# Batched transformer block: full attention, windowed-attention layers and gated MLP

A Trainium2 kernel in raw Bass, and a series of changes to it. Each change is traced through the code, then its result is given.

Five engine programs run side by side and meet only through counting semaphores; `Signal.at(turn, n)` gives the count `turn * per + n + raised` for a batch or layer. For each batch element, `middle_part` finishes a full attention, and `layer_part` then runs twice: query, key and value projections in eight jobs, 32 windowed-attention steps, an output projection, a layer norm and a gated MLP. In a step the Scalar engine's `exps` fills one of four `p_win` slots, Pool scales that slot in place, PE transposes it through PSUM bank 4, and `values` multiplies the transposed weights by `v_win` into bank 5. Between these pieces each compute engine advances a generator, `aside`, which carries work for the next batch element. PSUM is one buffer `ps` of eight banks shared by every phase, so the waits must order each bank's readers against its next writer.

## The inputs

The reference program's inputs, by name, type and shape:

~~~text
L0_attn_x: float32 [8, 1024, 128]
L0_attn_time_decay: float32 [128]
L0_attn_time_first: float32 [128]
L0_attn_time_shift: float32 [1, 1, 128]
L0_attn_Wk: float32 [128, 128]
L0_attn_Wv: float32 [128, 128]
L0_attn_Wr: float32 [128, 128]
L0_attn_Wck: float32 [512, 128]
L0_attn_Wcv: float32 [128, 512]
L0_attn_Wcr: float32 [128, 128]
L0_attn_ln1_w: float32 [128]
L0_attn_ln1_b: float32 [128]
L0_attn_ln2_w: float32 [128]
L0_attn_ln2_b: float32 [128]
L0_ffn_cn_w1: float32 [128, 128]
L0_ffn_cn_b1: float32 [128]
L0_ffn_cn_w2: float32 [128, 64]
L0_ffn_cn_b2: float32 [64]
L0_ffn_cn_w3: float32 [64, 32]
L0_ffn_cn_b3: float32 [32]
L0_ffn_cn_w4: float32 [32, 1]
L0_ffn_cn_b4: float32 [1]
L0_ffn_gc_w1: float32 [128, 64]
L0_ffn_gc_b1: float32 [64]
L0_ffn_gc_w2: float32 [64, 32]
L0_ffn_gc_b2: float32 [32]
L0_ffn_gc_w3: float32 [32, 1]
L0_ffn_gc_b3: float32 [1]
L0_ffn_adaptive_range: float32 [1]
L1_attn_wavelengths: float32 [128]
L1_attn_phase_bias: float32 [128]
L1_attn_Wq: float32 [128, 128]
L1_attn_bq: float32 [128]
L1_attn_Wk: float32 [128, 128]
L1_attn_bk: float32 [128]
L1_attn_Wv: float32 [128, 128]
L1_attn_bv: float32 [128]
L1_attn_Wo: float32 [128, 128]
L1_attn_bo: float32 [128]
L1_ffn_wqkv: float32 [2, 128, 1536]
L1_ffn_q_scale: float32 [2, 64]
L1_ffn_k_scale: float32 [2, 64]
L1_ffn_wo: float32 [2, 512, 128]
L1_ffn_ln_g: float32 [2, 128]
L1_ffn_ln_b: float32 [2, 128]
L1_ffn_w1: float32 [2, 128, 682]
L1_ffn_b1: float32 [2, 682]
L1_ffn_w2: float32 [2, 341, 128]
L1_ffn_b2: float32 [2, 128]
~~~

## The kernel

This version passes the check below. Parts that the changes do not touch are left out, as marked.

~~~python
from contextlib import ExitStack
import numpy as np
import concourse.bass as bass
from concourse import mybir
from concourse.alu_op_type import AluOpType as ALU
F32 = mybir.dt.float32
BF16 = mybir.dt.bfloat16
ACT = mybir.ActivationFunctionType
AX = mybir.AxisListType.X
B, T, D = 8, 1024, 128
P = 128
NT = T // P
HALF = 512
LAYERS = 2
HEADS, DH, WIN = 8, 64, 64
INNER = HEADS * DH
PAIRS = HEADS // 2
HID = int(D * 4 * 2 / 3)
CHUNKS = [(0, 128), (128, 128), (256, HID - 256)]
KEYS = P + WIN
EPS = 1e-5
QK_SCALE = 8.0
CYCLES = 3
FF = 4 * D
TWO_PI = 6.283185307179586
# ... lines 26 to 28 left out
ROUND = 12582912.0
PI_IN = float(np.nextafter(np.float32(np.pi), np.float32(0)))
FRONT = {}
# ... lines 32 to 38 left out
FRONT_COLS = _at
VEC = {n: i for i, n in enumerate(
    ["ln1_w", "ln1_b", "ln2_w", "ln2_b", "ts", "u", "cn_b1", "cn_b2", "cn_b3", "cn_b4",
     "gc_b1", "gc_b2", "gc_b3", "ar", "wave", "phase", "bq", "bk", "bv", "bo"])}
CST = {n: i for i, n in enumerate(["eps", "eps_sq", "tiny", "ln_1024", "half_pi"])}
DER = {n: i for i, n in enumerate(
    ["neg_ts", "one_plus_ts", "one_minus_ts", "half_gc_b3", "half_cn_b4", "ar7", "ar3",
     "inv_wave", "theta_q0", "theta_k0", "wave_eps", "half_u"])}
LVEC = {n: i for i, n in enumerate(
    ["qs", "qs_r", "ks", "ks_r", "ln_g", "ln_b", "b1a0", "b1a1", "b1a2", "b1g0", "b1g1", "b1g2", "b2"])}
C_ID, C_TW, C_PAIR, C_HEAD = slice(0, 128), slice(128, 256), slice(256, 384), slice(384, 386)
C_CST = 386
CONST_COLS = C_CST + len(CST)
WQK_COLS = 4 * PAIRS * P
LAYER_COLS = WQK_COLS + INNER + PAIRS * D
MLP_COLS = 2 * HID + len(CHUNKS) * D
class Signal:
    def __init__(self, ctx, nc, name, per, raised=0):
        self.sem = ctx.enter_context(nc.semaphore(name))
        self.per = per
        self.raised = raised
    def at(self, turn, n):
        return turn * self.per + n + self.raised
def build(nc, x_d, front_d, vec_d, layer_d, mlp_d, lvec_d, const_d, table_d, mask_d, out_d):
    ctx = ExitStack()
    with ctx:
        def sb(name, shape, dt=F32):
            return ctx.enter_context(nc.sbuf_tensor(name, shape, dt))
# ... lines 67 to 81 left out
        def w(name, rows=P):
            return front[0:rows, FRONT[name]]
        def v(name, rows=P):
            return vec[0:rows, VEC[name]:VEC[name] + 1]
        def dv(name):
            return der[:, DER[name]:DER[name] + 1]
        def cst(name):
            return const[:, C_CST + CST[name]:C_CST + CST[name] + 1]
        def lv(name, rows=P):
            return lvec[0:rows, LVEC[name]:LVEC[name] + 1]
# ... lines 92 to 114 left out
        def as_t(a):
            return a[:, 0:T].rearrange("p (n d) -> p n d", n=NT)
# ... lines 117 to 120 left out
        def cut(cols):
            at[0] += cols
            return work[:, at[0] - cols:at[0]]
# ... lines 124 to 153 left out
        ps = ctx.enter_context(nc.psum_tensor("ps", [P, 8, HALF], F32))
        def both(n):
            return ps[:, n:n + 2, :]
        def flat(a):
            return a[:, :, :].rearrange("p (c n) d -> p c (n d)", c=2)
        def halves(a):
            return a.rearrange("p (c n) -> p c n", c=2)
        def sig(name, per=1, raised=0):
            return Signal(ctx, nc, name, per, raised)
# ... lines 163 to 196 left out
        pv_ps, pv_r, pv_sb = sig("pv_ps", NT), sig("pv_r", NT), sig("pv_sb", NT)
        at_ps, at_sb, ao_ps, ao_sb = sig("at_ps"), sig("at_sb"), sig("ao_ps"), sig("ao_sb")
        gate1, prod1, prod1_ps, out_done = sig("gate1"), sig("prod1", 2), sig("prod1_ps"), sig("out_done", raised=1)
        UNITS = 2 * len(CHUNKS)
        JOBS = PAIRS * 2
        STEPS = PAIRS * NT
        TURN = 3
        LAG = TURN + 1
        STEP_SLOTS = (0, 2, 4, 6, 7)
        TAIL_SLOTS = 4 + UNITS
        shifted, copied, copied2 = sig("shifted"), sig("copied"), sig("copied2")
        qk4_ps, vw_ps, vw_sb = sig("qk4_ps", 4 * JOBS), sig("vw_ps", NT), sig("vw_sb", NT)
        sq_sb, norm_ps, norm_ln, norm_ex = sig("sq_sb", 2 * JOBS), sig("norm_ps", JOBS), sig("norm_ln", JOBS), sig("norm_ex", JOBS)
        qn_ln, qn_ex, qn_cl = sig("qn_ln", JOBS), sig("qn_ex"), sig("qn_cl")
        rotated, q_sum, k_sum, k_done = sig("rotated", 4 * JOBS), sig("q_sum", JOBS), sig("k_sum", JOBS), sig("k_done", JOBS)
        s_ps, s_top, s_neg, p_sb = sig("s_ps", STEPS), sig("s_top", STEPS), sig("s_neg", STEPS), sig("p_sb", STEPS)
        pt_ps = sig("pt_ps", STEPS)
        pt_sb = [sig("pt_sb_act", STEPS // 2), sig("pt_sb_dve", STEPS // 2)]
        p_den, p_norm = sig("p_den", STEPS), sig("p_norm", STEPS)
        o_ps, o_sb = sig("o_ps", STEPS), sig("o_sb", STEPS)
        wo_ps, y_mid = sig("wo_ps", raised=1), sig("y_mid")
        shifted2, lnl_tp, lnl_stats, lnl_mv, lnl_log, lnl_rstd = (
            sig("shifted2"), sig("lnl_tp"), sig("lnl_stats"), sig("lnl_mv"), sig("lnl_log"), sig("lnl_rstd"))
        lnl_t, lnl_ps, lnl_c = sig("lnl_t"), sig("lnl_ps"), sig("lnl_c")
        up_ps, gelu_sb, up_sb = sig("up_ps", UNITS), sig("gelu_sb", UNITS), sig("up_sb", UNITS)
        down_ps, y_done = sig("down_ps"), sig("y_done", raised=1)
        block = ctx.enter_context(nc.Block())
        @block.sync
        def _(sp):
            sp.dma_start(front[:, :], front_d).then_inc(w_in.sem, 16)
            sp.dma_start(vec[:, :], vec_d).then_inc(w_in.sem, 16)
            sp.dma_start(const[:, :], const_d).then_inc(w_in.sem, 16)
            sp.dma_start(table[:, :, :], table_d).then_inc(w_in.sem, 16)
            sp.dma_start(work[:, 0:P + 2 * KEYS], mask_d).then_inc(w_in.sem, 16)
            def tokens(a, b):
                return a[b].rearrange("(n p) c -> p n c", p=P)
            def batch(b, more):
                if more:
                    sp.wait_ge(x_mid_done.sem, x_mid_done.at(b, 1))
                    sp.dma_start(x_in[:, :, :], tokens(x_d, b + 1)).then_inc(x_loaded.sem, 16)
                for l in range(LAYERS):
                    li = b * LAYERS + l
                    sp.wait_ge(wo_ps.sem, wo_ps.at(li, 0))
                    sp.dma_start(layer_w[:, :], layer_d[l]).then_inc(lw_loaded.sem, 16)
                    sp.wait_ge(y_done.sem, y_done.at(li, 0))
                    sp.dma_start(mlp_w[:, :], mlp_d[l]).then_inc(mlp_loaded.sem, 16)
                    sp.dma_start(lvec[:, :], lvec_d[l]).then_inc(mlp_loaded.sem, 16)
                sp.wait_ge(out_done.sem, out_done.at(b, 1))
                sp.dma_start(tokens(out_d, b), out_tt).then_inc(out_sent.sem, 16)
            sp.dma_start(x_in[:, :, :], tokens(x_d, 0)).then_inc(x_loaded.sem, 16)
            with sp.Fori(0, B - 1) as b:
                batch(b, True)
            batch(B - 1, False)
            sp.wait_ge(out_sent.sem, out_sent.at(B, 0))
        @block.tensor
        def _(pe):
            mm = nc.tensor.matmul
            def two(bank, lhsT, rhs, rows=P, start=True, stop=True):
                for c in range(2):
                    last = mm(ps[0:rows, bank + c, :], lhsT, rhs[:, c * HALF:(c + 1) * HALF], start=start, stop=stop)
                return last
            def turn8(bank, tiles):
                for i in range(NT):
                    last = nc.tensor.transpose(ps[:, bank + i // 4, (i % 4) * P:(i % 4 + 1) * P], tiles(i), ident)
                return last
# ... lines 262 to 374 left out
            def finish(bn):
                pe.wait_ge(prod1.sem, prod1.at(bn, 0))
                turn8(4, lambda i: s_att[:, i * P:(i + 1) * P]).then_inc(prod1_ps.sem, 1)
            def similarities(b, after):
                pe.wait_ge(trig.sem, trig.at(b, 4))
                for n in range(2 * NT):
                    c, kt = n // NT, n % NT
                    if n == 2:
                        pe.wait_ge(y_done.sem, y_done.at(b * LAYERS, 0))
                    if n == NT and after:
                        finish(b)
# ... lines 386 to 391 left out
            def middle_part(b, aside):
                pe.wait_ge(va_sb.sem, va_sb.at(b, 1))
                pe.wait_ge(out_done.sem, out_done.at(b, 0))
                for m in range(NT):
                    pe.wait_ge(sim_exp.sem, sim_exp.at(b, NT if m < NT // 2 else 2 * NT))
                    if m >= 2:
                        pe.wait_ge(pv_sb.sem, pv_sb.at(b, m - 1))
                    for kt in range(NT):
                        last = mm(ps[:, 4 + m % 2, 0:D + 1], p_att[:, kt, m * P:(m + 1) * P], v_att[:, kt, :],
                                  start=(kt == 0), stop=(kt == NT - 1))
                    last.then_inc(pv_ps.sem, 1)
                    next(aside, None)
                pe.wait_ge(pv_sb.sem, pv_sb.at(b, NT))
                turn8(0, lambda i: o_tt[:, i, :]).then_inc(at_ps.sem, 1)
                pe.wait_ge(at_sb.sem, at_sb.at(b, 1))
                two(4, w("ao"), att_c).then_inc(ao_ps.sem, 1)
            def layer_part(li, b, l, aside):
                wqk = layer_w[:, 0:WQK_COLS].rearrange("p (k h d) -> p k h d", k=4, h=PAIRS)
                wv = layer_w[:, WQK_COLS:WQK_COLS + INNER]
                wo = layer_w[:, WQK_COLS + INNER:].rearrange("p (h d) -> p h d", h=PAIRS)
                w1 = mlp_w[:, 0:2 * HID]
                w2 = mlp_w[:, 2 * HID:].rearrange("p (j d) -> p j d", j=len(CHUNKS))
                pe.wait_ge(lw_loaded.sem, lw_loaded.at(li, 16))
                pe.wait_ge(y_done.sem, y_done.at(li, 0))
                pe.wait_ge(shifted.sem, shifted.at(li, 1))
                pe.wait_ge(copied.sem, copied.at(li, 1))
                for i in range(JOBS + 1):
                    hp, c = i // 2, i % 2
                    if i < JOBS:
                        cols = h_s[:, c * HALF:(c + 1) * HALF]
                        for kind in range(4):
                            if kind == 3:
                                if i >= 2:
                                    pe.wait_ge(qn_ln.sem, qn_ln.at(li, i - 1))
                                if i == 1:
                                    pe.wait_ge(vw_sb.sem, vw_sb.at(li, 1))
                                if i == 0 and l == 0:
                                    pe.wait_ge(ao_sb.sem, ao_sb.at(b, 1))
                                mm(ps[:, 4, :], h_s[:, i * P:(i + 1) * P], wv, start=True, stop=True).then_inc(vw_ps.sem, 1)
                            if i and kind % 2:
                                pe.wait_ge(rotated.sem, rotated.at(li, 4 * (i - 1) + kind + 1))
                            elif i:
                                pe.wait_ge(sq_sb.sem, sq_sb.at(li, 2 * (i - 1) + kind // 2 + 1))
                            mm(ps[:, kind, :], wqk[:, kind, hp, :], cols, start=True, stop=True).then_inc(qk4_ps.sem, 1)
                        next(aside, None)
                    if i:
                        pe.wait_ge(sq_sb.sem, sq_sb.at(li, 2 * i))
                        if i >= 2:
                            pe.wait_ge(norm_ln.sem, norm_ln.at(li, i - 1))
                        mm(ps[:, 5, :], pair_ones, squares[:, (i - 1) % 2, 1, :], start=True, stop=True)
                        pe.wait_ge(vw_sb.sem, vw_sb.at(li, min(i + 1, JOBS)))
                        if i == JOBS:
                            pe.wait_ge(qn_ln.sem, qn_ln.at(li, i - 1))
                        for t in range(4):
                            last = mm(ps[:, 4, 2 * t:2 * t + 2], squares[:, (i - 1) % 2, 0, t * P:(t + 1) * P], head_ones,
# ... lines 447 to 449 left out
                def scores(n):
                    hp, m = n // NT, n % NT
                    bank = 2 * (n % 2)
                    if m == 0:
                        pe.wait_ge(k_done.sem, k_done.at(li, 2 * hp + 2))
                        pe.wait_ge(q_sum.sem, q_sum.at(li, 2 * hp + 2))
                    if n == 0:
                        pe.wait_ge(sq_sb.sem, sq_sb.at(li, 2 * JOBS))
                        pe.wait_ge(rotated.sem, rotated.at(li, 4 * JOBS))
                    if n >= 2:
                        pe.wait_ge(p_sb.sem, p_sb.at(li, n - 1))
                    for e in range(2):
                        mm(ps[:, bank + e, 0:KEYS], ident16, first_mask if m == 0 else band_mask, start=True, stop=False)
                    for e in range(2):
                        rows = slice(e * DH, (e + 1) * DH)
                        last = mm(ps[:, bank + e, 0:KEYS], q_rot[rows, hp, m * P:(m + 1) * P],
                                  k_rot[rows, hp, m * P:m * P + KEYS], start=False, stop=True)
                    last.then_inc(s_ps.sem, 1)
                def turn_p(n):
                    m = n % NT
                    if n == 0:
                        pe.wait_ge(qn_ln.sem, qn_ln.at(li, JOBS))
                        pe.wait_ge(norm_ln.sem, norm_ln.at(li, JOBS))
                    pe.wait_ge(p_norm.sem, p_norm.at(li, n + 1))
                    if n:
                        pe.wait_ge(pt_sb[(n - 1) % 2].sem, pt_sb[(n - 1) % 2].at(li, (n - 1) // 2 + 1))
                    for e in range(2):
                        for ch in range(2):
                            if m or ch:
                                last = nc.tensor.transpose(ps[:, 4, (2 * e + ch) * P:(2 * e + ch + 1) * P],
                                                           p_win[:, n % 4, e, ch * P:(ch + 1) * P], ident)
                    last.then_inc(pt_ps.sem, 1)
                def values(n):
                    hp, m = n // NT, n % NT
                    pe.wait_ge(pt_sb[n % 2].sem, pt_sb[n % 2].at(li, n // 2 + 1))
                    if n:
                        pe.wait_ge(o_sb.sem, o_sb.at(li, n))
                    for e in range(2):
                        for ch in range(2):
                            if m or ch:
                                last = mm(ps[e * DH:(e + 1) * DH, 5, 0:P], v_win[:, m - 1 + ch, 2 * hp + e, :],
                                          pt_win[:, n % 3, e, ch, :], start=(ch == 0 or m == 0), stop=(ch == 1))
                    last.then_inc(o_ps.sem, 1)
                for n in range(STEPS + LAG):
                    if n < STEPS:
                        scores(n)
                    if TURN <= n < STEPS + TURN:
                        turn_p(n - TURN)
                    if n >= LAG:
                        values(n - LAG)
                    if n % 8 in STEP_SLOTS:
                        next(aside, None)
                pe.wait_ge(o_sb.sem, o_sb.at(li, STEPS))
                for c in range(2):
                    for hp in range(PAIRS):
                        last = mm(ps[:, c, :], wo[:, hp, :], ff[:, hp, c * HALF:(c + 1) * HALF],
                                  start=(hp == 0), stop=(hp == PAIRS - 1))
                last.then_inc(wo_ps.sem, 1)
                next(aside, None)
                pe.wait_ge(shifted2.sem, shifted2.at(li, 1))
                pe.wait_ge(copied2.sem, copied2.at(li, 1))
                turn8(2, lambda i: h_s[:, i * P:(i + 1) * P]).then_inc(lnl_tp.sem, 1)
                next(aside, None)
                pe.wait_ge(lnl_t.sem, lnl_t.at(li, 1))
                turn8(4, lambda i: ln_t[:, i, :]).then_inc(lnl_ps.sem, 1)
                next(aside, None)
                pe.wait_ge(mlp_loaded.sem, mlp_loaded.at(li, 32))
                pe.wait_ge(lnl_c.sem, lnl_c.at(li, 1))
                for u in range(UNITS):
                    j, c = u // 2, u % 2
                    lo, n = CHUNKS[j]
                    if u >= 3:
                        pe.wait_ge(up_sb.sem, up_sb.at(li, u - 2))
                    for k, o in enumerate((lo, HID + lo)):
                        last = mm(ps[0:n, 2 * (u % 3) + k, :], w1[:, o:o + n], ln_c[:, c * HALF:(c + 1) * HALF], start=True, stop=True)
                    last.then_inc(up_ps.sem, 1)
                    next(aside, None)
                pe.wait_ge(up_sb.sem, up_sb.at(li, UNITS))
                for c in range(2):
                    for j, (lo, n) in enumerate(CHUNKS):
                        last = mm(ps[:, c, :], w2[0:n, j, :], ff[0:n, j, c * HALF:(c + 1) * HALF],
                                  start=(j == 0), stop=(j == len(CHUNKS) - 1))
                last.then_inc(down_ps.sem, 1)
                next(aside, None)
            def batch(b, aside):
                middle_part(b, aside)
                for l in range(LAYERS):
                    layer_part(b * LAYERS + l, b, l, aside)
                for _ in aside:
                    pass
            for _ in block0(0):
                pass
            similarities(0, after=False)
            with pe.Fori(0, B - 1) as b:
# ... lines 544 to 548 left out
        def _(act):
            fn = nc.scalar.activation
            act.wait_ge(ready0.sem, 1)
            def rsqrt_of(k, turn, have, log, out):
                act.wait_ge(have.sem, have.at(turn, 1))
                fn(log_a[:, k, :], mv[:, k, :, 1], ACT.Ln, bias=cst("eps")).then_inc(log.sem, 1)
                act.wait_ge(log.sem, log.at(turn, 1))
                fn(rstd[:, k, :], log_a[:, k, :], ACT.Exp, scale=-0.5).then_inc(out.sem, 1)
            def block0(b):
                yield
                act.wait_ge(ln0_mv.sem, ln0_mv.at(b, 1))
                fn(log_a[:, 0, :], mv[:, 0, :, 1], ACT.Ln, bias=cst("eps")).then_inc(ln0_logs.sem, 1)
                fn(log_b[:, :], mv[:, 0, :, 1], ACT.Ln, bias=cst("eps_sq"), scale=1.0 + EPS).then_inc(ln0_logs.sem, 1)
                act.wait_ge(ln0_logs.sem, ln0_logs.at(b, 1))
                fn(rstd[:, 0, :], log_a[:, 0, :], ACT.Exp, scale=-0.5).then_inc(ln0_rstd.sem, 1)
                yield
                yield
                act.wait_ge(ln0_logd.sem, ln0_logd.at(b, 1))
                fn(rstd2[:, :], log_b[:, :], ACT.Exp, scale=0.5).then_inc(ln0_rstd.sem, 1)
                for _ in range(4):
                    yield
                act.wait_ge(hn_ps.sem, hn_ps.at(b, 1))
                fn(halves(h_pad[:, 1:T + 1]), both(6), ACT.Identity, bias=v("ln1_b"), scale=v("ln1_w")).then_inc(h_c.sem, 1)
                for _ in range(5):
                    yield
# ... lines 574 to 667 left out
                fn(v_att[:, :, 0:D].rearrange("p (c n) d -> p c n d", c=2),
                   ps[:, 6:8, :].rearrange("p c (n d) -> p c n d", d=D), ACT.Copy).then_inc(va_sb.sem, 1)
                yield
                for n, (r, co) in enumerate([(k_c, e_a), (v_c, e_b)]):
                    act.wait_ge(reduced.sem, reduced.at(b, n + 1))
                    fn(co[:, :], r[:, :], ACT.Abs).then_inc(abs_s.sem, 1)
                    act.wait_ge(abs_s.sem, abs_s.at(b, n + 1))
                    fn(co[:, :], co[:, :], ACT.Sin, bias=cst("half_pi"), scale=-1.0).then_inc(trig.sem, 1)
                    fn(r[:, :], r[:, :], ACT.Sin).then_inc(trig.sem, 1)
                    yield
                    yield
            def finish(bn):
                act.wait_ge(y_done.sem, y_done.at(bn * LAYERS, 0))
                fn(gate_c, y[:, :], ACT.Tanh, scale=0.5).then_inc(gate1.sem, 1)
            def similarities(b, after):
                if after:
                    finish(b)
                for n in range(2 * NT):
                    c, kt = n // NT, n % NT
                    act.wait_ge(sim_ps.sem, sim_ps.at(b, n + 1))
                    fn(p_att[:, kt, c * HALF:(c + 1) * HALF], ps[:, (n + 2) % 4, :], ACT.Exp, scale=D ** -0.5).then_inc(sim_exp.sem, 1)
            def shift(li, b):
                act.wait_ge(y_in.sem, y_in.at(b, 1))
                act.wait_ge(y_done.sem, y_done.at(li, 0))
                fn(h_s[64:P, 1:T], y[64:P, 0:T - 1], ACT.Copy).then_inc(shifted.sem, 1)
            def middle_part(b, aside):
                shift(b * LAYERS, b)
                for m in range(NT):
                    next(aside, None)
                act.wait_ge(at_ps.sem, at_ps.at(b, 1))
                fn(halves(att_c), both(0), ACT.Identity, bias=v("bv")).then_inc(at_sb.sem, 1)
                act.wait_ge(ao_ps.sem, ao_ps.at(b, 1))
                fn(halves(s_att[:, :]), both(4), ACT.Identity, bias=v("bo")).then_inc(ao_sb.sem, 1)
            def layer_part(li, aside):
                for i in range(JOBS + 1):
                    if i < JOBS:
                        if i >= 2:
                            act.wait_ge(norm_ps.sem, norm_ps.at(li, i - 1))
                        for kind in range(2):
                            act.wait_ge(rotated.sem, rotated.at(li, 4 * i + 2 * kind + 1))
                            fn(squares[:, i % 2, kind, :], ps[:, 2 * kind, :], ACT.Square).then_inc(sq_sb.sem, 1)
                        act.wait_ge(vw_ps.sem, vw_ps.at(li, i + 1))
                        fn(v_win[:, i, :, :], ps[:, 4, :].rearrange("p (h d) -> p h d", h=HEADS), ACT.Copy).then_inc(vw_sb.sem, 1)
                        next(aside, None)
                    if i:
                        act.wait_ge(norm_ps.sem, norm_ps.at(li, i))
                        if i >= 3:
                            act.wait_ge(k_done.sem, k_done.at(li, i - 2))
                        fn(rn_k[:, (i - 1) % 2, :], ps[:, 5, :], ACT.Ln, bias=cst("tiny"), scale=2.0 ** 20).then_inc(norm_ln.sem, 1)
                        fn(rn_q[:, 8 * (i - 1):8 * i], ps[:, 4, 0:8], ACT.Ln, bias=cst("tiny"), scale=2.0 ** 20).then_inc(qn_ln.sem, 1)
                        act.wait_ge(norm_ln.sem, norm_ln.at(li, i))
                        fn(rn_k[:, (i - 1) % 2, :], rn_k[:, (i - 1) % 2, :], ACT.Exp, bias=cst("ln_1024"), scale=-0.5).then_inc(norm_ex.sem, 1)
                        next(aside, None)
                act.wait_ge(qn_ln.sem, qn_ln.at(li, JOBS))
                fn(rn_q[:, :], rn_q[:, :], ACT.Exp, bias=cst("ln_1024"), scale=-0.5).then_inc(qn_ex.sem, 1)
                def exps(n):
                    hp, m = n // NT, n % NT
                    if n >= 4:
                        act.wait_ge(pt_ps.sem, pt_ps.at(li, n - 3))
                    act.wait_ge(s_neg.sem, s_neg.at(li, n + 1))
                    for e in range(2):
                        col = (hp * NT + m) * 2 + e
                        last = fn(p_win[:, n % 4, e, 2 * P - KEYS:], ps[:, 2 * (n % 2) + e, 0:KEYS], ACT.Exp,
                                  bias=neg_top[:, n % 4, e:e + 1], scale=rn_q[:, col:col + 1],
                                  accum_out=den[:, n % 4, e:e + 1])
                    last.then_inc(p_sb.sem, 1)
                def copy_pt(n):
                    act.wait_ge(pt_ps.sem, pt_ps.at(li, n + 1))
                    if n >= 3:
                        act.wait_ge(o_ps.sem, o_ps.at(li, n - 2))
                    lo = 0 if n % NT else 1
                    fn(pt_win[:, n % 3, :, lo:, :], ps[:, 4, :].rearrange("p (e c k) -> p e c k", e=2, c=2)[:, :, lo:, :],
                       ACT.Copy).then_inc(pt_sb[0].sem, 1)
                for n in range(STEPS + LAG):
                    if n < STEPS:
                        exps(n)
                    if TURN <= n < STEPS + TURN and (n - TURN) % 2 == 0:
                        copy_pt(n - TURN)
                    if n % 8 in STEP_SLOTS:
                        next(aside, None)
                next(aside, None)
                act.wait_ge(y_mid.sem, y_mid.at(li, 1))
                fn(h_s[64:P, 1:T], y[64:P, 0:T - 1], ACT.Copy).then_inc(shifted2.sem, 1)
                next(aside, None)
                rsqrt_of(1, li, lnl_mv, lnl_log, lnl_rstd)
                act.wait_ge(mlp_loaded.sem, mlp_loaded.at(li, 32))
                act.wait_ge(lnl_ps.sem, lnl_ps.at(li, 1))
                fn(halves(ln_c), both(4), ACT.Identity, bias=lv("ln_b"), scale=lv("ln_g")).then_inc(lnl_c.sem, 1)
                next(aside, None)
                for u in range(UNITS):
                    n = CHUNKS[u // 2][1]
                    act.wait_ge(up_ps.sem, up_ps.at(li, u + 1))
                    if u >= 3:
                        act.wait_ge(up_sb.sem, up_sb.at(li, u - 2))
                    fn(gelus[0:n, u % 3, :], ps[0:n, 2 * (u % 3) + 1, :], ACT.Gelu, bias=lv(f"b1g{u // 2}", n)).then_inc(gelu_sb.sem, 1)
                    next(aside, None)
                next(aside, None)
            def batch(b, aside):
                middle_part(b, aside)
                for l in range(LAYERS):
                    if l:
                        shift(b * LAYERS + l, b)
                    layer_part(b * LAYERS + l, aside)
                for _ in aside:
                    pass
# ... lines 773 to 781 left out
        def _(dve):
# ... lines 783 to 785 left out
            for n, s in enumerate((out_sent, out_done, wo_ps, y_done)):
                nc.vector.memset(seed[:, n:n + 1], 0.0).then_inc(s.sem, 1)
            nc.vector.memset(v_att[:, :, D:D + 1], 1.0)
            nc.vector.memset(p_win[:, :, :, 0:2 * P - KEYS], 0.0).then_inc(setup.sem, 1)
            dve.wait_ge(w_in.sem, 16 * 5)
            nc.vector.tensor_copy(mask[:, :], work[:, 0:P + 2 * KEYS])
# ... lines 792 to 808 left out
            def moments(k, turn, src, have, done):
                for i in range(NT):
                    last = nc.vector.bn_stats(stats[:, k, i, :], src(i))
                last.then_inc(have.sem, 1)
                dve.wait_ge(have.sem, have.at(turn, 1))
                nc.vector.memset(carrier[:, k:k + 1], 0.0)
                for i in range(NT):
                    last = nc.vector.bn_aggr(mv[:, k, i, :], stats[:, k, i, :])
                last.then_inc(done.sem, 1)
            def normalise(k, dst, src):
                for i in range(NT):
                    last = ts_(dst[:, i, :], src(i), mv[:, k, i, 0:1], rstd[:, k, i:i + 1], ALU.subtract, ALU.mult)
                return last
            def bank_tile(bank):
                return lambda i: ps[:, bank + i // 4, (i % 4) * P:(i % 4 + 1) * P]
# ... lines 824 to 986 left out
            def finish(bn):
                dve.wait_ge(y_done.sem, y_done.at(bn * LAYERS, 0))
                dve.wait_ge(ao_sb.sem, ao_sb.at(bn, 0))
                tt(s_att[:, :], s_att[:, :], y[:, :], ALU.mult).then_inc(prod1.sem, 1)
                dve.wait_ge(prod1.sem, prod1.at(bn - 1, 1))
                dve.wait_ge(gate1.sem, gate1.at(bn, 0))
                stt(s_att[:, :], gate_c, 1.0, s_att[:, :], ALU.add, ALU.mult).then_inc(prod1.sem, 1)
                dve.wait_ge(prod1_ps.sem, prod1_ps.at(bn, 0))
                stt(flat(out_tt), both(4), 0.5, flat(x_mid), ALU.mult, ALU.add).then_inc(out_done.sem, 1)
            def similarities(b, after):
                if after:
                    finish(b)
                    dve.wait_ge(out_done.sem, out_done.at(b, 0))
                dve.wait_ge(y_c.sem, y_c.at(b, 1))
                nc.vector.tensor_copy(y[:, :], xn1[:, :]).then_inc(y_in.sem, 1)
                dve.wait_ge(y_in.sem, y_in.at(b, 1))
                dve.wait_ge(x_new.sem, x_new.at(b, 1))
                nc.vector.tensor_copy(x_mid[:, :, :], x_in[:, :, :]).then_inc(x_mid_done.sem, 1)
            def middle_part(b, aside):
                for m in range(NT):
                    dve.wait_ge(pv_ps.sem, pv_ps.at(b, m + 1))
                    nc.vector.reciprocal(rden_att[:, m:m + 1], ps[:, 4 + m % 2, D:D + 1]).then_inc(pv_r.sem, 1)
                    dve.wait_ge(pv_r.sem, pv_r.at(b, m + 1))
                    ts_(o_tt[:, m, :], ps[:, 4 + m % 2, 0:D], rden_att[:, m:m + 1], None, ALU.mult).then_inc(pv_sb.sem, 1)
                    next(aside, None)
                dve.wait_ge(out_sent.sem, out_sent.at(b, 0))
            def layer_part(li, aside):
                nc.vector.tensor_copy(h_s[0:64, :], y[0:64, :]).then_inc(copied.sem, 1)
                dve.wait_ge(mlp_loaded.sem, mlp_loaded.at(li, 32))
                dve.wait_ge(qk4_ps.sem, qk4_ps.at(li, 1))
                nc.vector.memset(k_rot[:, :, 0:WIN], 0.0)
                for i in range(JOBS + 2):
                    if i >= 2:
                        hp, c, slot = (i - 2) // 2, i % 2, i % 2
                        dve.wait_ge(k_sum.sem, k_sum.at(li, i - 1))
                        dve.wait_ge(q_sum.sem, q_sum.at(li, i - 1))
                        dve.wait_ge(norm_ex.sem, norm_ex.at(li, i - 1))
                        stt(k_rot[:, hp, WIN + c * HALF:WIN + (c + 1) * HALF], rn_k[:, slot, :], 1e12, rot[:, slot, 2, :],
                            ALU.min, ALU.mult).then_inc(k_done.sem, 1)
                        dve.wait_ge(k_done.sem, k_done.at(li, i - 1))
                    if i < JOBS:
                        hp, c = i // 2, i % 2
                        for kind, scale in enumerate(("qs", "qs_r", "ks", "ks_r")):
                            dve.wait_ge(qk4_ps.sem, qk4_ps.at(li, 4 * i + kind + 1))
                            stt(rot[:, i % 2, kind, :], ps[:, kind, :], lv(scale), table[:, kind, c * HALF:(c + 1) * HALF],
                                ALU.mult, ALU.mult).then_inc(rotated.sem, 1)
                        next(aside, None)
                    if 1 <= i <= JOBS:
                        next(aside, None)
                dve.wait_ge(qn_ex.sem, qn_ex.at(li, 1))
                ts_(rn_q[:, :], rn_q[:, :], 1e12, None, ALU.min).then_inc(qn_cl.sem, 1)
                dve.wait_ge(qn_cl.sem, qn_cl.at(li, 1))
                def tops(n):
                    hp, m = n // NT, n % NT
                    dve.wait_ge(s_ps.sem, s_ps.at(li, n + 1))
                    nc.vector.tensor_reduce(top_s[:, n % 4, :], ps[:, 2 * (n % 2):2 * (n % 2) + 2, 0:KEYS], axis=AX,
                                            op=ALU.max).then_inc(s_top.sem, 1)
                    dve.wait_ge(s_top.sem, s_top.at(li, n + 1))
                    col = (hp * NT + m) * 2
                    stt(neg_top[:, n % 4, :], top_s[:, n % 4, :], -1.0, rn_q[:, col:col + 2], ALU.mult, ALU.mult).then_inc(s_neg.sem, 1)
                def copy_pt(n):
                    dve.wait_ge(pt_ps.sem, pt_ps.at(li, n + 1))
                    if n >= 3:
                        dve.wait_ge(o_ps.sem, o_ps.at(li, n - 2))
                    nc.vector.tensor_copy(pt_win[:, n % 3, :, :, :],
                                          ps[:, 4, :].rearrange("p (e c k) -> p e c k", e=2, c=2)).then_inc(pt_sb[1].sem, 1)
                def sums_of_weights(n):
                    dve.wait_ge(p_sb.sem, p_sb.at(li, n + 1))
                    if n >= 4:
                        dve.wait_ge(p_norm.sem, p_norm.at(li, n - 3))
                    nc.vector.reciprocal(rden[:, n % 4, :], den[:, n % 4, :]).then_inc(p_den.sem, 1)
                def outputs(n):
                    hp, m = n // NT, n % NT
                    dve.wait_ge(o_ps.sem, o_ps.at(li, n + 1))
                    nc.vector.tensor_copy(ff[:, hp, m * P:(m + 1) * P], ps[:, 5, 0:P]).then_inc(o_sb.sem, 1)
                for n in range(STEPS + LAG):
                    if n < STEPS:
# ... lines 1064 to 1067 left out
                        copy_pt(n - TURN)
                    if n >= LAG:
                        outputs(n - LAG)
                    if n % 8 in STEP_SLOTS:
                        next(aside, None)
                next(aside, None)
                dve.wait_ge(wo_ps.sem, wo_ps.at(li, 1))
                tt(halves(y[:, :]), halves(y[:, :]), both(0), ALU.add).then_inc(y_mid.sem, 1)
                dve.wait_ge(y_mid.sem, y_mid.at(li, 1))
                nc.vector.tensor_copy(h_s[0:64, :], y[0:64, :]).then_inc(copied2.sem, 1)
                dve.wait_ge(lnl_tp.sem, lnl_tp.at(li, 1))
                moments(1, li, bank_tile(2), lnl_stats, lnl_mv)
                next(aside, None)
                dve.wait_ge(lnl_rstd.sem, lnl_rstd.at(li, 1))
                normalise(1, ln_t, bank_tile(2)).then_inc(lnl_t.sem, 1)
                next(aside, None)
                for u in range(UNITS):
                    j, c = u // 2, u % 2
                    n = CHUNKS[j][1]
                    dve.wait_ge(gelu_sb.sem, gelu_sb.at(li, u + 1))
                    stt(ff[0:n, j, c * HALF:(c + 1) * HALF], ps[0:n, 2 * (u % 3), :], lv(f"b1a{j}", n), gelus[0:n, u % 3, :],
                        ALU.add, ALU.mult).then_inc(up_sb.sem, 1)
                    next(aside, None)
                dve.wait_ge(down_ps.sem, down_ps.at(li, 1))
                stt(halves(y[:, :]), both(0), lv("b2"), halves(y[:, :]), ALU.add, ALU.add).then_inc(y_done.sem, 1)
                dve.wait_ge(y_done.sem, y_done.at(li, 1))
                next(aside, None)
            def batch(b, aside):
                middle_part(b, aside)
                for l in range(LAYERS):
                    layer_part(b * LAYERS + l, aside)
                for _ in aside:
                    pass
# ... lines 1101 to 1109 left out
        def _(pool):
            add = nc.gpsimd.tensor_tensor
            def block0(b):
                for _ in range(71):
                    yield
                for j in range(4):
                    pool.wait_ge(kc_relu.sem, kc_relu.at(b, j + 1))
                    add(relus[j][:, 0:T], relus[j][:, 0:T], relus[j][:, 0:T], ALU.mult).then_inc(kc_sq.sem, 1)
                    yield
                    yield
            def layer_part(li, aside):
                for i in range(JOBS):
                    hp, c = i // 2, i % 2
                    pool.wait_ge(rotated.sem, rotated.at(li, 4 * i + 2))
                    add(q_rot[:, hp, c * HALF:(c + 1) * HALF], rot[:, i % 2, 0, :], rot[:, i % 2, 1, :], ALU.add).then_inc(q_sum.sem, 1)
                    pool.wait_ge(rotated.sem, rotated.at(li, 4 * i + 4))
                    add(rot[:, i % 2, 2, :], rot[:, i % 2, 2, :], rot[:, i % 2, 3, :], ALU.add).then_inc(k_sum.sem, 1)
                    next(aside, None)
                    next(aside, None)
                for n in range(STEPS + LAG):
                    if 1 <= n <= STEPS:
                        p = p_win[:, (n - 1) % 4, :, 2 * P - KEYS:]
                        pool.wait_ge(p_den.sem, p_den.at(li, n))
                        add(p, p, rden[:, (n - 1) % 4, :].rearrange("p (e u) -> p e u", u=1).broadcast_to((P, 2, KEYS)),
                            ALU.mult).then_inc(p_norm.sem, 1)
                    if n % 8 in STEP_SLOTS:
                        next(aside, None)
                for _ in range(TAIL_SLOTS):
                    next(aside, None)
            def batch(b, aside):
                for m in range(NT):
                    next(aside, None)
                for l in range(LAYERS):
                    layer_part(b * LAYERS + l, aside)
                for _ in aside:
                    pass
            for _ in block0(0):
                pass
            with pool.Fori(0, B - 1) as b:
                batch(b, block0(b + 1))
            batch(B - 1, iter(()))
def _pad_rows(a, rows=P, cols=None):
    a = np.asarray(a, np.float32)
    if a.ndim == 1:
        return _pad_rows(a[:, None], rows)[:, 0]
    out = np.zeros((rows, cols or a.shape[1]), np.float32)
    out[:a.shape[0], :a.shape[1]] = a
    return out
def _column(a, repeat=False):
    a = np.asarray(a, np.float32).reshape(-1)
    return np.repeat(a, P) if repeat else _pad_rows(a)
def _by_chunk(a):
    a = _pad_rows(a, -(-a.shape[0] // P) * P)
    return a.reshape(-1, P, a.shape[1]).transpose(1, 0, 2).reshape(P, -1)
def _constants():
# ... lines 1165 to 1186 left out
    table = np.stack([np.tile(cos * scale, (4, 1)) * f(QK_SCALE), sign_rows(sin * scale) * f(QK_SCALE),
                      np.tile(cos / scale, (4, 1)), sign_rows(sin / scale)], axis=1).astype(f)
# ... lines 1189 to 1192 left out
def _layout(i):
    f = lambda n: np.asarray(i[n], np.float32)
    A, G, C, W = "L0_attn_", "L0_ffn_", "L1_attn_", "L1_ffn_"
# ... lines 1196 to 1219 left out
def kernel(**inputs):
# ... lines 1221 to 1228 left out
    args = [nc.dram_tensor(n, a.shape, mybir.dt.from_np(a.dtype), kind="ExternalInput").ap() for n, a in arrays.items()]
    out = nc.dram_tensor("out", (B, T, D), F32, kind="ExternalOutput").ap()
# ... lines 1231 to 1234 left out
~~~

## The check

Each version is built for the chip and then run in the instruction-level simulator with its race detector on. The run must end, and the outputs must be finite and agree with the reference within bounds. A version can fail by a data race (a PSUM bank conflict among them), a semaphore race, a deadlock, NaN or inf, wrong values, a read of memory that it has not written, or a refusal by the build. The simulator fills memory that was never written with NaN and refuses most reads of bytes that still belong to an earlier tile.

## Change 1, to the kernel above

~~~diff
--- before.py
+++ after.py
@@ -200,9 +200,9 @@
         UNITS = 2 * len(CHUNKS)
         JOBS = PAIRS * 2
         STEPS = PAIRS * NT
-        TURN = 3
+        TURN = 2
         LAG = TURN + 1
-        STEP_SLOTS = (0, 2, 4, 6, 7)
+        STEP_SLOTS = (0, 2, 4, 6)
         TAIL_SLOTS = 4 + UNITS
         shifted, copied, copied2 = sig("shifted"), sig("copied"), sig("copied2")
         qk4_ps, vw_ps, vw_sb = sig("qk4_ps", 4 * JOBS), sig("vw_ps", NT), sig("vw_sb", NT)
@@ -217,7 +217,7 @@
         wo_ps, y_mid = sig("wo_ps", raised=1), sig("y_mid")
         shifted2, lnl_tp, lnl_stats, lnl_mv, lnl_log, lnl_rstd = (
             sig("shifted2"), sig("lnl_tp"), sig("lnl_stats"), sig("lnl_mv"), sig("lnl_log"), sig("lnl_rstd"))
-        lnl_t, lnl_ps, lnl_c = sig("lnl_t"), sig("lnl_ps"), sig("lnl_c")
+        lnl_t, lnl_ps, lnl_c = sig("lnl_t", 2), sig("lnl_ps", 2), sig("lnl_c", 2)
         up_ps, gelu_sb, up_sb = sig("up_ps", UNITS), sig("gelu_sb", UNITS), sig("up_sb", UNITS)
         down_ps, y_done = sig("down_ps"), sig("y_done", raised=1)
         block = ctx.enter_context(nc.Block())
@@ -510,14 +510,18 @@
                 pe.wait_ge(copied2.sem, copied2.at(li, 1))
                 turn8(2, lambda i: h_s[:, i * P:(i + 1) * P]).then_inc(lnl_tp.sem, 1)
                 next(aside, None)
-                pe.wait_ge(lnl_t.sem, lnl_t.at(li, 1))
-                turn8(4, lambda i: ln_t[:, i, :]).then_inc(lnl_ps.sem, 1)
+                for c in range(2):
+                    pe.wait_ge(lnl_t.sem, lnl_t.at(li, c + 1))
+                    for t in range(4):
+                        last = nc.tensor.transpose(ps[:, 4 + c, t * P:(t + 1) * P], ln_t[:, 4 * c + t, :], ident)
+                    last.then_inc(lnl_ps.sem, 1)
                 next(aside, None)
                 pe.wait_ge(mlp_loaded.sem, mlp_loaded.at(li, 32))
-                pe.wait_ge(lnl_c.sem, lnl_c.at(li, 1))
                 for u in range(UNITS):
                     j, c = u // 2, u % 2
                     lo, n = CHUNKS[j]
+                    if u < 2:
+                        pe.wait_ge(lnl_c.sem, lnl_c.at(li, c + 1))
                     if u >= 3:
                         pe.wait_ge(up_sb.sem, up_sb.at(li, u - 2))
                     for k, o in enumerate((lo, HID + lo)):
@@ -706,8 +710,6 @@
                         for kind in range(2):
                             act.wait_ge(rotated.sem, rotated.at(li, 4 * i + 2 * kind + 1))
                             fn(squares[:, i % 2, kind, :], ps[:, 2 * kind, :], ACT.Square).then_inc(sq_sb.sem, 1)
-                        act.wait_ge(vw_ps.sem, vw_ps.at(li, i + 1))
-                        fn(v_win[:, i, :, :], ps[:, 4, :].rearrange("p (h d) -> p h d", h=HEADS), ACT.Copy).then_inc(vw_sb.sem, 1)
                         next(aside, None)
                     if i:
                         act.wait_ge(norm_ps.sem, norm_ps.at(li, i))
@@ -748,11 +750,12 @@
                 next(aside, None)
                 act.wait_ge(y_mid.sem, y_mid.at(li, 1))
                 fn(h_s[64:P, 1:T], y[64:P, 0:T - 1], ACT.Copy).then_inc(shifted2.sem, 1)
+                rsqrt_of(1, li, lnl_mv, lnl_log, lnl_rstd)
                 next(aside, None)
-                rsqrt_of(1, li, lnl_mv, lnl_log, lnl_rstd)
                 act.wait_ge(mlp_loaded.sem, mlp_loaded.at(li, 32))
-                act.wait_ge(lnl_ps.sem, lnl_ps.at(li, 1))
-                fn(halves(ln_c), both(4), ACT.Identity, bias=lv("ln_b"), scale=lv("ln_g")).then_inc(lnl_c.sem, 1)
+                for c in range(2):
+                    act.wait_ge(lnl_ps.sem, lnl_ps.at(li, c + 1))
+                    fn(ln_c[:, c * HALF:(c + 1) * HALF], ps[:, 4 + c, :], ACT.Identity, bias=lv("ln_b"), scale=lv("ln_g")).then_inc(lnl_c.sem, 1)
                 next(aside, None)
                 for u in range(UNITS):
                     n = CHUNKS[u // 2][1]
@@ -1027,6 +1030,9 @@
                     if i < JOBS:
                         hp, c = i // 2, i % 2
                         for kind, scale in enumerate(("qs", "qs_r", "ks", "ks_r")):
+                            if kind == 3:
+                                dve.wait_ge(vw_ps.sem, vw_ps.at(li, i + 1))
+                                nc.vector.tensor_copy(v_win[:, i, :, :], ps[:, 4, :].rearrange("p (h d) -> p h d", h=HEADS)).then_inc(vw_sb.sem, 1)
                             dve.wait_ge(qk4_ps.sem, qk4_ps.at(li, 4 * i + kind + 1))
                             stt(rot[:, i % 2, kind, :], ps[:, kind, :], lv(scale), table[:, kind, c * HALF:(c + 1) * HALF],
                                 ALU.mult, ALU.mult).then_inc(rotated.sem, 1)
@@ -1079,7 +1085,11 @@
                 moments(1, li, bank_tile(2), lnl_stats, lnl_mv)
                 next(aside, None)
                 dve.wait_ge(lnl_rstd.sem, lnl_rstd.at(li, 1))
-                normalise(1, ln_t, bank_tile(2)).then_inc(lnl_t.sem, 1)
+                tile = bank_tile(2)
+                for i in range(NT):
+                    last = ts_(ln_t[:, i, :], tile(i), mv[:, 1, i, 0:1], rstd[:, 1, i:i + 1], ALU.subtract, ALU.mult)
+                    if i % 4 == 3:
+                        last.then_inc(lnl_t.sem, 1)
                 next(aside, None)
                 for u in range(UNITS):
                     j, c = u // 2, u % 2
~~~

The change shortens TURN to 2, drops one aside slot per eight steps, moves the `v_win` copy to the Vector engine, runs `rsqrt_of` earlier, and splits the `ln_t`/`ln_c` hand-off into halves. Two things are to be checked: whether the `vw_ps` and `vw_sb` waits order every use of PSUM bank 4 without a cycle, and whether each `lnl_c` count covers the half and banks used after it.

In job `i` PE fills bank 4 twice: with the V matmul that raises `vw_ps`, then, for `i >= 1`, with the norms of job `i - 1` in columns 0 to 7. DVE copies behind `vw_ps.at(li, i + 1)`, and the norm matmuls wait `vw_sb.at(li, min(i + 1, JOBS))`. The next V matmul waits `qn_ln.at(li, i - 1)`, raised after the Scalar engine read the previous norms; job 1 waits `vw_sb.at(li, 1)`. DVE's copy stands between kinds 2 and 3, where PE issues the V matmul, and its `norm_ex.at(li, i - 1)` comes from an earlier job. Every use is ordered and no circle forms.

DVE raises `lnl_t` at `i` = 3 and 7. PE then fills bank 4 and bank 5, raising `lnl_ps` twice, and the Scalar engine raises `lnl_c` once per half. `u = 0` needs half 0 and count 1. `u = 1` needs half 1 and overwrites banks 2 and 3; its count 2 lies behind the second `lnl_t`, after DVE's last read of them. `u = 2` refills banks 4 and 5, both read by count 2. The earlier `rsqrt_of` waits `lnl_mv`, which DVE raises before its matching aside slot. The waits of the step functions name step numbers, not `TURN`, so the shorter lag leaves `p_win`, `pt_win` and banks 4 and 5 guarded; PE still issues `scores(n)` before `turn_p(n - 2)`, and all four compute engines read the same `STEP_SLOTS`.

Verdict: it passes the check.

Result: the version passed the check.

## Change 2, on top of change 1

~~~diff
--- before.py
+++ after.py
@@ -477,7 +477,7 @@
                         for ch in range(2):
                             if m or ch:
                                 last = nc.tensor.transpose(ps[:, 4, (2 * e + ch) * P:(2 * e + ch + 1) * P],
-                                                           p_win[:, n % 4, e, ch * P:(ch + 1) * P], ident)
+                                                           p_win[:, n % 3, e, ch * P:(ch + 1) * P], ident)
                     last.then_inc(pt_ps.sem, 1)
                 def values(n):
                     hp, m = n // NT, n % NT
@@ -490,14 +490,18 @@
                                 last = mm(ps[e * DH:(e + 1) * DH, 5, 0:P], v_win[:, m - 1 + ch, 2 * hp + e, :],
                                           pt_win[:, n % 3, e, ch, :], start=(ch == 0 or m == 0), stop=(ch == 1))
                     last.then_inc(o_ps.sem, 1)
+                pe.wait_ge(k_done.sem, k_done.at(li, JOBS))
+                pe.wait_ge(q_sum.sem, q_sum.at(li, JOBS))
+                pe.wait_ge(qn_ln.sem, qn_ln.at(li, JOBS))
+                pe.wait_ge(norm_ln.sem, norm_ln.at(li, JOBS))
                 for n in range(STEPS + LAG):
                     if n < STEPS:
                         scores(n)
-                    if TURN <= n < STEPS + TURN:
-                        turn_p(n - TURN)
+                    if 2 <= n < STEPS + 2:
+                        turn_p(n - 2)
                     if n >= LAG:
                         values(n - LAG)
-                    if n % 8 in STEP_SLOTS:
+                    if n % 2 == 0:
                         next(aside, None)
                 pe.wait_ge(o_sb.sem, o_sb.at(li, STEPS))
                 for c in range(2):
@@ -507,16 +511,13 @@
                 last.then_inc(wo_ps.sem, 1)
                 next(aside, None)
                 pe.wait_ge(shifted2.sem, shifted2.at(li, 1))
-                pe.wait_ge(copied2.sem, copied2.at(li, 1))
                 turn8(2, lambda i: h_s[:, i * P:(i + 1) * P]).then_inc(lnl_tp.sem, 1)
                 next(aside, None)
-                for c in range(2):
-                    pe.wait_ge(lnl_t.sem, lnl_t.at(li, c + 1))
-                    for t in range(4):
-                        last = nc.tensor.transpose(ps[:, 4 + c, t * P:(t + 1) * P], ln_t[:, 4 * c + t, :], ident)
-                    last.then_inc(lnl_ps.sem, 1)
+                pe.wait_ge(lnl_t.sem, lnl_t.at(li, 1))
+                turn8(4, lambda i: ln_t[:, i, :]).then_inc(lnl_ps.sem, 1)
                 next(aside, None)
                 pe.wait_ge(mlp_loaded.sem, mlp_loaded.at(li, 32))
+                pe.wait_ge(lnl_c.sem, lnl_c.at(li, 1))
                 for u in range(UNITS):
                     j, c = u // 2, u % 2
                     lo, n = CHUNKS[j]
~~~

The change indexes `p_win` modulo 3 in `turn_p`, adds waits ahead of the step loop, writes slots and lag as literals, drops the `copied2` wait, and makes PE's layer-norm transposes one `turn8`. Two things are to be checked: whether `turn_p(n)` reads the `p_win` slot that `exps(n)` and Pool wrote, and whether PE's `lnl_ps` increments reach every count the Scalar engine awaits.

`exps(n)` writes `p_win[:, n % 4, ...]`, and Pool scales `p_win[:, (n - 1) % 4, ...]` one loop index later, the same slot. PE's index is now `n % 3`, which agrees for steps 0, 1 and 2. `turn_p(3)` waits `p_norm.at(li, 4)`, the scaling of slot 3, and transposes slot 0.

Slot 0 belongs to steps 0 and 4. `exps(4)` refills it after `pt_ps.at(li, 1)`, which counts `turn_p(0)` alone, and Pool rewrites it for step 4 behind `p_den.at(li, 5)`, which rests on `exps(4)`. Nothing in that chain waits for `turn_p(3)`, and `turn_p(3)` does not wait for a fifth `p_norm`. PE's read and Pool's write of slot 0 are a data race.

PE now raises `lnl_ps` once per layer, while the Scalar engine waits for counts 1 and 2 in layer 0; the second never comes. `lnl_t.at(li, 1)` also covers only four of the eight `ln_t` tiles, and without `copied2` the `h_s[0:64]` copy is unordered. All three stand behind the step loop, so the slot race is met first.

Verdict: it fails with a data race.

Result: the version failed with a data race.

~~~text
RaceCondition: Single-core race (core 0)
WRITE(p_win) without proper synchronization with prior op READ(p_win) which is PE instruction #370, but this WRITE is only synchronized with PE instructions through #368.
Prior Instruction I-786 :  PE Matmult out=[dt.float32@ps_set+2176:[[4096, 128], [1, 128]]] in=[dt.float32@const_set:[[391, 128], [1, 128]], dt.float32@p_win_set+128:[[2048, 128], [1, 128]]] start_tensor_calc=True stop_tensor_calc=True is_transpose=True tile_size=(128, 128) tile_position=(0, 0) 
Current Instruction I-8780 :  PL TensorTensor wait:S[p_den]>=R[Pool_tmp_8777] out=[dt.float32@p_win_set+64:[[2048, 128], [256, 2], [1, 192]]] in=[dt.float32@p_win_set+64:[[2048, 128], [256, 2], [1, 192]], dt.float32@rden_set:[[8, 128], [1, 2], [0, 192]]] op=AluOpType.mult  update:S[p_norm]++1
~~~

## Change 3, to the kernel above

~~~diff
--- before.py
+++ after.py
@@ -467,9 +467,6 @@
                     last.then_inc(s_ps.sem, 1)
                 def turn_p(n):
                     m = n % NT
-                    if n == 0:
-                        pe.wait_ge(qn_ln.sem, qn_ln.at(li, JOBS))
-                        pe.wait_ge(norm_ln.sem, norm_ln.at(li, JOBS))
                     pe.wait_ge(p_norm.sem, p_norm.at(li, n + 1))
                     if n:
                         pe.wait_ge(pt_sb[(n - 1) % 2].sem, pt_sb[(n - 1) % 2].at(li, (n - 1) // 2 + 1))
@@ -477,7 +474,7 @@
                         for ch in range(2):
                             if m or ch:
                                 last = nc.tensor.transpose(ps[:, 4, (2 * e + ch) * P:(2 * e + ch + 1) * P],
-                                                           p_win[:, n % 4, e, ch * P:(ch + 1) * P], ident)
+                                                           p_win[:, n % 3, e, ch * P:(ch + 1) * P], ident)
                     last.then_inc(pt_ps.sem, 1)
                 def values(n):
                     hp, m = n // NT, n % NT
@@ -490,14 +487,18 @@
                                 last = mm(ps[e * DH:(e + 1) * DH, 5, 0:P], v_win[:, m - 1 + ch, 2 * hp + e, :],
                                           pt_win[:, n % 3, e, ch, :], start=(ch == 0 or m == 0), stop=(ch == 1))
                     last.then_inc(o_ps.sem, 1)
+                pe.wait_ge(k_done.sem, k_done.at(li, JOBS))
+                pe.wait_ge(q_sum.sem, q_sum.at(li, JOBS))
+                pe.wait_ge(qn_ln.sem, qn_ln.at(li, JOBS))
+                pe.wait_ge(norm_ln.sem, norm_ln.at(li, JOBS))
                 for n in range(STEPS + LAG):
                     if n < STEPS:
                         scores(n)
-                    if TURN <= n < STEPS + TURN:
-                        turn_p(n - TURN)
+                    if 2 <= n < STEPS + 2:
+                        turn_p(n - 2)
                     if n >= LAG:
                         values(n - LAG)
-                    if n % 8 in STEP_SLOTS:
+                    if n % 2 == 0:
                         next(aside, None)
                 pe.wait_ge(o_sb.sem, o_sb.at(li, STEPS))
                 for c in range(2):
@@ -507,7 +508,6 @@
                 last.then_inc(wo_ps.sem, 1)
                 next(aside, None)
                 pe.wait_ge(shifted2.sem, shifted2.at(li, 1))
-                pe.wait_ge(copied2.sem, copied2.at(li, 1))
                 turn8(2, lambda i: h_s[:, i * P:(i + 1) * P]).then_inc(lnl_tp.sem, 1)
                 next(aside, None)
                 pe.wait_ge(lnl_t.sem, lnl_t.at(li, 1))
~~~

The change makes PE's `turn_p` trail `scores` by two steps with `p_win` modulo 3, moves waits ahead of the step loop, advances PE's aside on even steps, and drops the `copied2` wait. Two things are to be checked: whether `turn_p(n)` reads the `p_win` slot written for step n, and whether `h_s[0:64]` is complete before PE's `turn8(2, ...)` reads it.

PE now issues `turn_p(n - 2)` at loop index `n`, so `turn_p(3)` stands at index 5 after `scores(5)`. It waits `p_norm.at(li, 4)` and `pt_sb[0].at(li, 2)`. The second is the Scalar engine's `copy_pt(2)`; that engine still uses `TURN = 3`, so the copy follows `exps(5)` in its strict FIFO queue. `exps(4)` has therefore already written step 4 into slot `4 % 4 = 0`.

`turn_p(3)` reads slot `3 % 3 = 0`, although step 3 lies in slot 3. Pool scales slot 0 for step 4 and thereby raises `p_norm` to 5, but PE waited for 4, which ends at Pool's step 3. Pool's write and PE's read of slot 0 have no order between them: a data race on `p_win`, with another step's weights read whichever comes first.

`turn8(2, ...)` reads all 128 partitions of `h_s`. `shifted2` covers rows 64 to 127; rows 0 to 63 are DVE's copy, which raises `copied2`, and both copies only share `y_mid` behind them. Dropping that wait is a second race, but it lies after the step loop, so the first is met earlier.

Verdict: it fails with a data race.

Result: the version failed with a data race.

~~~text
RaceCondition: Single-core race (core 0)
READ(p_win) without proper synchronization with prior op WRITE(p_win) which is Pool instruction #30, but this READ is only synchronized with Pool instructions through #29.
Prior Instruction I-8732 :  PL TensorTensor wait:S[p_den]>=R[Pool_tmp_8729] out=[dt.float32@p_win_set+64:[[2048, 128], [256, 2], [1, 192]]] in=[dt.float32@p_win_set+64:[[2048, 128], [256, 2], [1, 192]], dt.float32@rden_set:[[8, 128], [1, 2], [0, 192]]] op=AluOpType.mult  update:S[p_norm]++1
Current Instruction I-777 :  PE Matmult wait:S[pt_sb_act]>=R[PE_tmp_492] out=[dt.float32@ps_set+2048:[[4096, 128], [1, 128]]] in=[dt.float32@const_set:[[391, 128], [1, 128]], dt.float32@p_win_set:[[2048, 128], [1, 128]]] start_tensor_calc=True stop_tensor_calc=True is_transpose=True tile_size=(128, 128) tile_position=(0, 0) 
~~~

## Change 4, on top of change 1

~~~diff
--- before.py
+++ after.py
@@ -214,12 +214,12 @@
         pt_sb = [sig("pt_sb_act", STEPS // 2), sig("pt_sb_dve", STEPS // 2)]
         p_den, p_norm = sig("p_den", STEPS), sig("p_norm", STEPS)
         o_ps, o_sb = sig("o_ps", STEPS), sig("o_sb", STEPS)
-        wo_ps, y_mid = sig("wo_ps", raised=1), sig("y_mid")
+        wo_half, wo_ps, y_mid = sig("wo_half"), sig("wo_ps", raised=1), sig("y_mid")
         shifted2, lnl_tp, lnl_stats, lnl_mv, lnl_log, lnl_rstd = (
             sig("shifted2"), sig("lnl_tp"), sig("lnl_stats"), sig("lnl_mv"), sig("lnl_log"), sig("lnl_rstd"))
         lnl_t, lnl_ps, lnl_c = sig("lnl_t", 2), sig("lnl_ps", 2), sig("lnl_c", 2)
         up_ps, gelu_sb, up_sb = sig("up_ps", UNITS), sig("gelu_sb", UNITS), sig("up_sb", UNITS)
-        down_ps, y_done = sig("down_ps"), sig("y_done", raised=1)
+        down_ps, y_done = sig("down_ps", 2), sig("y_done", raised=1)
         block = ctx.enter_context(nc.Block())
         @block.sync
         def _(sp):
@@ -504,6 +504,8 @@
                     for hp in range(PAIRS):
                         last = mm(ps[:, c, :], wo[:, hp, :], ff[:, hp, c * HALF:(c + 1) * HALF],
                                   start=(hp == 0), stop=(hp == PAIRS - 1))
+                    if c == 0:
+                        last.then_inc(wo_half.sem, 1)
                 last.then_inc(wo_ps.sem, 1)
                 next(aside, None)
                 pe.wait_ge(shifted2.sem, shifted2.at(li, 1))
@@ -533,7 +535,7 @@
                     for j, (lo, n) in enumerate(CHUNKS):
                         last = mm(ps[:, c, :], w2[0:n, j, :], ff[0:n, j, c * HALF:(c + 1) * HALF],
                                   start=(j == 0), stop=(j == len(CHUNKS) - 1))
-                last.then_inc(down_ps.sem, 1)
+                    last.then_inc(down_ps.sem, 1)
                 next(aside, None)
             def batch(b, aside):
                 middle_part(b, aside)
@@ -1099,7 +1101,9 @@
                         ALU.add, ALU.mult).then_inc(up_sb.sem, 1)
                     next(aside, None)
                 dve.wait_ge(down_ps.sem, down_ps.at(li, 1))
-                stt(halves(y[:, :]), both(0), lv("b2"), halves(y[:, :]), ALU.add, ALU.add).then_inc(y_done.sem, 1)
+                stt(y[:, 0:HALF], ps[:, 0, :], lv("b2"), y[:, 0:HALF], ALU.add, ALU.add)
+                dve.wait_ge(down_ps.sem, down_ps.at(li, 2))
+                stt(y[:, HALF:T], ps[:, 1, :], lv("b2"), y[:, HALF:T], ALU.add, ALU.add).then_inc(y_done.sem, 1)
                 dve.wait_ge(y_done.sem, y_done.at(li, 1))
                 next(aside, None)
             def batch(b, aside):
~~~

The change adds a `wo_half` increment, raises `down_ps` once per output half, and splits the final update of `y` into two instructions, each behind its own `down_ps` wait. Two things are to be checked: whether each `down_ps.at` count is reached only once the bank read next is final, and whether `y_done`, raised by the second instruction, covers both halves of `y` for every reader.

`down_ps` now has `per` 2, so layer `li` starts at `2 * li`. PE raises it inside `for c in range(2)`, on the third chunk's matmul of each half: `2 * li + 1` when bank 0 is summed, `2 * li + 2` when bank 1 is. The PSUM page of the Trainium skill states that matmuls complete in program order, so each count covers all three chunks of its bank. DVE reads `ps[:, 0, :]` after `down_ps.at(li, 1)`, while PE writes a different bank, and `ps[:, 1, :]` after `down_ps.at(li, 2)`. The extra `wo_half` increment has no waiter and holds nothing back.

The two updates touch columns 0 to 511 and 512 to 1023 of `y`, so neither needs the other's result. DVE's queue is strict FIFO, so the second update's single `y_done` increment covers both halves, as `moments` already relies on for the last of its eight `bn_stats`. `y_done` stays at one per layer above the seed, which is what `y_done.at(li, 1)` asks. DVE's own next read of `y` stands behind that wait, and the Scalar engine's `shift` and PE's next layer wait for the same count.

Verdict: it passes the check.

Result: the version passed the check.
